# A change to a kernel

A Trainium2 kernel in Tile. Each change is traced through the code before it is run; then its result is given, and at the end why.

## The inputs

From the reference program:

~~~python
kernel_name = 'mk_adaln_d1_jaxref_r4_c5a041'
~~~

The reference program's inputs, by name, type and shape:

~~~text
L0_attn_x: float32 [16, 512, 256]
L0_attn_ln1_w: float32 [256]
L0_attn_ln1_b: float32 [256]
L0_attn_ln2_w: float32 [256]
L0_attn_ln2_b: float32 [256]
L0_attn_m1_W_in: float32 [1024, 256]
L0_attn_m1_conv_w: float32 [512, 4]
L0_attn_m1_conv_b: float32 [512]
L0_attn_m1_W_xp: float32 [144, 512]
L0_attn_m1_W_dt: float32 [512, 16]
L0_attn_m1_dt_b: float32 [512]
L0_attn_m1_A_log: float32 [512, 64]
L0_attn_m1_D: float32 [512]
L0_attn_m1_W_out: float32 [256, 512]
L0_attn_m2_W_in: float32 [1024, 256]
L0_attn_m2_conv_w: float32 [512, 4]
L0_attn_m2_conv_b: float32 [512]
L0_attn_m2_W_xp: float32 [144, 512]
L0_attn_m2_W_dt: float32 [512, 16]
L0_attn_m2_dt_b: float32 [512]
L0_attn_m2_A_log: float32 [512, 64]
L0_attn_m2_D: float32 [512]
L0_attn_m2_W_out: float32 [256, 512]
L0_ffn_w1_w: float32 [1024, 256]
L0_ffn_w1_s: float32 [1024]
L0_ffn_w2_w: float32 [1024, 256]
L0_ffn_w2_s: float32 [1024]
L0_ffn_h1_w: float32 [1024, 1024]
L0_ffn_h1_s: float32 [1024]
L0_ffn_h2_w: float32 [1024, 1024]
L0_ffn_h2_s: float32 [1024]
L0_ffn_w3_w: float32 [256, 1024]
L0_ffn_w3_s: float32 [256]
L0_c: float32 [16, 256]
L0_wmod: float32 [256, 1536]
~~~

## The kernel

This version passes the check below. Parts that the changes do not touch are left out, as marked.

~~~python
from contextlib import ExitStack
import concourse.bass as bass
import concourse.tile as tile
from concourse import mybir
from concourse._compat import with_exitstack
from concourse.masks import make_identity
F32 = mybir.dt.float32
F32R = mybir.dt.float32r
AF = mybir.ActivationFunctionType
ALU = mybir.AluOpType
PSUM = bass.MemoryType.PSUM
DRAM = bass.MemoryType.DRAM
EPS = 1e-5
LN_SET = "natural_log_exp_and_others"
LOG = []
ORDERED = (mybir.EngineType.PE, mybir.EngineType.Activation, mybir.EngineType.DVE, mybir.EngineType.Pool)
class _Timed:
    PRICE = {"V": (0.065, 1.04e-3), "S": (0.055, 0.833e-3), "G": (0.1, 2.2e-3)}
    def __init__(self, eng, name, clk):
        self.eng, self.name, self.clk = eng, name, clk
    def __getattr__(self, attr):
        fn = getattr(self.eng, attr)
        if self.name == "T":
            return fn
        def call(*args, **kw):
            if args and hasattr(args[0], "shape") and len(args[0].shape) > 1:
                n = 1
                for d in args[0].shape[1:]:
                    n *= d
                fix, per = self.PRICE[self.name]
                self.clk[self.name] += fix + per * n
            elif attr == "preload_act_table_set":
                self.clk[self.name] += 2.6
            return fn(*args, **kw)
        return call
def _check(tc, alog, ws, wr, flag):
    nc = tc.nc
    V, S, G, T = nc.vector, nc.scalar, nc.gpsimd, nc.tensor
    P = 128
    with tc.tile_pool(name="kp", bufs=1) as kp, tc.tile_pool(name="kw", bufs=3) as kw, \
            tc.tile_pool(name="kps", bufs=1, space=PSUM) as kps:
        n = len(ws)
        bad = kp.tile([P, n + 2], F32, name="kbad")
        ones = kp.tile([P, 1], F32, name="kones")
        G.memset(ones, 1.0)
        for s in range(2):
            al = kp.tile([P, 256], F32, name=f"kal{s}")
# ... lines 48 to 50 left out
        for i, w in enumerate(ws):
            t = kw.tile([P, 2048], F32, tag="kw", name=f"kw{i}")
# ... lines 53 to 56 left out
            h = kw.tile([P, 2048], F32R, tag="kh", name=f"kh{i}")
# ... lines 58 to 61 left out
        pb = kps.tile([1, n + 2], F32, name="kpb")
        T.matmul(pb, ones, bad, start=True, stop=True)
        r = kp.tile([1, n + 2], F32, name="kr")
        V.tensor_copy(r, pb)
        m = kp.tile([1, 1], F32, name="km")
# ... lines 67 to 69 left out
def adaln_mamba_kernel(tc, x, cT, wmod, lnw, w_in, convp, w_x, w_dt, alog, w_out,
                       f1, f2, fh1, fh2, f3, fs, s3, sel, bmask, half, out):
    nc = tc.nc
    with tc.tile_pool(name="fp", bufs=1) as fp, tc.tile_pool(name="wrp", bufs=1, space=DRAM) as wrp:
        flag = fp.tile([1, 1], mybir.dt.int32, name="flag")
        ws = [f1, f2, fh1[0:2], fh1[2:4], fh1[4:6], fh1[6:8], fh2[0:2], fh2[2:4], fh2[4:6], fh2[6:8], f3]
        wr = [wrp.tile([128, 2048], F32, name=f"wr{i}") for i in range(len(ws))]
# ... lines 77 to 85 left out
def _block(ctx, tc, wr, x, cT, wmod, lnw, w_in, convp, w_x, w_dt, alog, w_out,
# ... lines 87 to 89 left out
    V, S, G, T = (_Timed(e, n, clk) for e, n in ((nc.vector, "V"), (nc.scalar, "S"), (nc.gpsimd, "G"), (nc.tensor, "T")))
    dma = nc.sync.dma_start
    fast = wr is not None
    X = "f" if fast else "g"
    B, L, D = x.shape
    P = 128
    E, N = 512, 64
    NQ = 4
    NR = B // NQ
    CH = 32
    NCH = L // CH
    HALF = NCH // 2
    HID = 1024
    NM = HID // P
    WD = F32R if fast else F32
    NP = 2 if fast else 1
    ctx.enter_context(tc.manual_schedule(engines=set(ORDERED)))
    cp = ctx.enter_context(tc.tile_pool(name=X + "cp", bufs=1))
    p1 = ctx.enter_context(tc.tile_pool(name=X + "p1", bufs=1))
    p2 = ctx.enter_context(tc.tile_pool(name=X + "p2", bufs=2))
    p3 = ctx.enter_context(tc.tile_pool(name=X + "p3", bufs=3))
    ps1 = ctx.enter_context(tc.tile_pool(name=X + "ps1", bufs=1, space=PSUM))
    psw = ctx.enter_context(tc.tile_pool(name=X + "psw", bufs=1, space=PSUM))
    dr1 = ctx.enter_context(tc.tile_pool(name=X + "dr1", bufs=1, space=DRAM))
    dr4 = ctx.enter_context(tc.tile_pool(name=X + "dr4", bufs=4, space=DRAM))
    def wk(nm):
        return psw.tile([P, 512], F32, tag="wk", name=nm)
    ident = cp.tile([P, P], F32, name="ident")
    make_identity(nc, ident)
    S.preload_act_table_set(LN_SET)
    lnb = cp.tile([P, 4, D], F32, name="lnb")
    dma(lnb, lnw[None].broadcast_to([P, 4, D]))
    s3b = cp.tile([P, D], F32, name="s3b")
    dma(s3b, s3[None].broadcast_to([P, D]))
    fsb = cp.tile([P, 4, NM], F32, name="fsb")
    dma(fsb, fs)
    cvp, amat = [], []
    wdt = cp.tile([64, E], F32, name="wdt")
    for s in range(2):
        def ld(nm, src, shape):
            t_ = cp.tile(shape, F32, name=f"{nm}{s}")
            dma(t_, src)
            return t_
        dma(wdt[32 * s : 32 * s + 17], w_dt[s])
        cvp.append(ld("cvp", convp[s], [P, 6, 4]))
        na = 1 if fast else 256
        a_ = ld("amat", alog[s][:, 0:na], [P, na])
        S.activation(a_, a_, AF.Exp)
        V.tensor_scalar(a_, a_, -1.0, None, ALU.mult)
        amat.append(a_)
    hib = cp.tile([P, 2], F32, name="hib")
    dma(hib, half)
    selr = cp.tile([P, 4, 4, P], F32R, name="selr")
    for s in range(2):
        self_ = p2.tile([P, 2, 4, P], F32, tag="fw", name=f"self{s}")
        dma(self_, sel[:, 2 * s : 2 * s + 2])
        dst = selr[:, 2 * s : 2 * s + 2].rearrange("p a b c -> p (a b) c")
        src = self_.rearrange("p a b c -> p (a b) c")
        if fast:
            pa = wk(f"pa{s}")
            T.matmul(pa[:, 0:P], amat[s].broadcast_to([P, P]), ident, start=True, stop=True)
            ah = p2.tile([P, P], F32R, tag="sp", name=f"ah{s}")
            al = p1.tile([P, P], F32, tag="ll", name=f"al{s}")
            V.tensor_copy(ah, pa[:, 0:P])
            V.tensor_tensor(al, pa[:, 0:P], ah.bitcast(F32), ALU.subtract)
            V.tensor_scalar(al, al, hib[:, 1:2], None, ALU.mult)
            V.scalar_tensor_tensor(ah, ah.bitcast(F32), hib[:, 0:1], al, ALU.mult, ALU.add)
            V.tensor_tensor(dst, src, ah.bitcast(F32)[:, None, :].broadcast_to([P, 8, P]), ALU.mult)
        else:
            V.tensor_scalar(dst, src, hib[:, 0:1], None, ALU.mult)
    bm = cp.tile([P, 8, 2], F32, name="bm")
    dma(bm, bmask)
    dlo = cp.tile([64, P], F32, name="dlo")
    G.memset(dlo, 1.0)
    cst = []
    for s in range(2):
        row = []
        for i in range(2):
            t_ = cp.tile([P, NQ, 8, 32], F32, name=f"cst{s}{i}")
            G.memset(t_, 0.0)
            row.append(t_)
        cst.append(row)
    mod_d = dr1.tile([B, 6, D], F32, name="mod_d")
    ct = cp.tile([P, 2, B], F32, name="ct")
    dma(ct, cT)
    csl = cp.tile([P, 2, B], F32, name="csl")
    S.activation(csl, ct, AF.Silu)
    S.preload_act_table_set(LN_SET)
    for j in range(3):
        wm = p2.tile([P, 2, 512], F32, tag="fw", name=f"wm{j}")
        dma(wm, wmod[:, :, j * 512 : (j + 1) * 512])
        pm = wk(f"pm{j}")
        for k in range(2):
            T.matmul(pm[:B], csl[:, k, :], wm[:, k, :], start=(k == 0), stop=(k == 1))
        mo = p1.tile([B, 2, D], F32, tag="ysb", name=f"mo{j}")
        V.tensor_copy(mo, pm[:B].rearrange("p (a d) -> p a d", a=2))
        for a in range(2):
            i = 2 * j + a
            m = mo[:, a, :]
            if i in (1, 4):
                V.tensor_scalar(m, m, 1.0, None, ALU.add)
            if i in (2, 5):
                g1 = p1.tile([B, D], F32, tag="ll", name=f"g1_{i}")
                g2 = p1.tile([B, D], F32, tag="ee", name=f"g2_{i}")
                V.tensor_scalar(g1, m, 0.0, 2.0, ALU.is_ge, ALU.mult)
                V.tensor_scalar(g2, m, -1.0, None, ALU.mult)
                V.tensor_tensor(g2, m, g2, ALU.max)
                V.tensor_scalar(g2, g2, 0.25, None, ALU.max)
                V.tensor_scalar(g1, g1, -1.0, None, ALU.add)
                V.tensor_tensor(m, g1, g2, ALU.mult)
            dma(mod_d[:, i, :], m)
    mods = {}
    def mod_rows(r, a, b):
        if (r, a) not in mods:
            m = p1.tile([P, b - a, D], F32, tag=f"mod{a}", name=f"mod{r}_{a}")
            for q in range(NQ):
                dma(m[32 * q : 32 * q + 32], mod_d[NQ * r + q, a:b][None].broadcast_to([32, b - a, D]))
            mods[r, a] = m
        return mods[r, a]
    W, Q, BK, F, FD, AX, HV = "wait", "gpsimd", "bank", "fill", "filled", "table", "other table"
    xn_d, xm_d, xr_d = {}, {}, {}
    carry = {}
    ucur, dcur, bcur = {}, {}, {}
    ud_d, dd_d, bd_d, csb, gzs = {}, {}, {}, {}, {}
    ycm = {}
    ready = set()
    def g_norm(src, dst, nm):
        st = p1.tile([P, 2, 6], F32, tag="st" + nm[0], name=f"st{nm}")
        sm = p1.tile([P, 4, 2], F32, tag="sm" + nm[0], name=f"sm{nm}")
        mv = p1.tile([P, 2, 2], F32, tag="mv" + nm[0], name=f"mv{nm}")
        ve, nt, rs = sm[:, 0], sm[:, 1], sm[:, 2]
        for i in range(2):
            V.bn_stats(st[:, i], src[:, i])
        for i in range(2):
            V.bn_aggr(mv[:, i], st[:, i])
        V.tensor_scalar(ve, mv[:, :, 1], EPS, None, ALU.add)
        yield W, 1
        yield AX, 0
        S.activation(nt, ve, AF.Ln)
        S.activation(rs, nt, AF.Exp, scale=-0.5)
        yield W, 1
        V.tensor_tensor(nt, rs, rs, ALU.mult)
        V.tensor_tensor(nt, nt, ve, ALU.mult)
        V.tensor_scalar(nt, nt, -0.5, 1.5, ALU.mult, ALU.add)
        V.tensor_tensor(rs, rs, nt, ALU.mult)
        for i in range(2):
            V.tensor_scalar(dst[:, i], src[:, i], mv[:, i, 0:1], rs[:, i : i + 1], ALU.subtract, ALU.mult)
    def other_table(v, func):
        def part(a, b, back=False):
            S.activation(v[:, a:b], v[:, a:b], func)
            if back:
                S.preload_act_table_set(LN_SET)
        return [lambda: part(0, 512), lambda: part(512, 1536), lambda: part(1536, 2048, True)]
    def over2(row):
        return row[:, None, :].broadcast_to([P, 2, D])
    def tok_ap(buf, r, k):
        return buf[NQ * r : NQ * r + NQ, k * CH : (k + 1) * CH, :]
    def g_xn(r, c):
        h = p1.tile([P, 2, D], F32, tag="xta", name=f"xt{r}_{c}")
# ... lines 249 to 261 left out
        for i, k in enumerate(ks):
            d = dr1.tile([P, D], F32, tag=f"xnd{k}", name=f"xnd{r}_{k}", bufs=2)
            dma(d, h[:, i])
            xn_d[r, k] = d
    def g_prep(r, c):
        ks = (c, NCH - 1 - c)
        nm = f"{r}_{c}"
        while (r, ks[1]) not in xn_d:
            yield W, 1
        h = p1.tile([P, 2, D], F32, tag="xnp", name=f"xnl{nm}")
# ... lines 272 to 280 left out
        xT = p1.tile([P, 2, 2, P], F32, tag="xT", name=f"xT{nm}")
        S.activation(xT.rearrange("p s a b -> p (s a b)"), pt, AF.Copy)
        sil = p1.tile([P, 4, 4, P], F32, tag="sil", name=f"sil{nm}")
        def in_proj(s, hv):
            wi = p1.tile([P, 2, E], F32, tag="wi", name=f"wi{nm}_{s}{hv}")
            dma(wi, w_in[s][:, :, hv * E : (hv + 1) * E])
            yield W, 2
            yield BK, 0
            px = wk(f"px{nm}_{s}{hv}")
            for b in range(4):
                for kk in range(2):
                    T.matmul(px[:, b * P : (b + 1) * P], wi[:, kk, b * P : (b + 1) * P], xT[:, s, kk, :],
                             start=(kk == 0), stop=(kk == 1))
                    yield (F if b + kk < 4 else FD), 220
            return px
        for s in range(2):
            px = yield from in_proj(s, 0)
            xp = p1.tile([P, 4, NQ, CH + 3], F32, tag="xp", name=f"xp{nm}_{s}")
# ... lines 299 to 307 left out
            cr = p1.tile([P, 4, NQ, 3], F32, tag=f"cr{s}", name=f"cr{nm}_{s}")
# ... lines 309 to 312 left out
            ct_ = p1.tile([P, 4, NQ, CH], F32, tag="ee", name=f"ct{nm}_{s}")
# ... lines 314 to 327 left out
        def load_wx(s):
            wx = p1.tile([P, 4, 208], F32, tag="wi", name=f"wx{nm}_{s}")
            dma(wx, w_x[s])
            return wx
# ... lines 332 to 334 left out
        dts = {}
        def x_dbl(s, wx):
            xc = sil[:, s]
            yield BK, 0
            pd = wk(f"pd{nm}_{s}")
            for b in range(4):
                T.matmul(pd[0:16, P : 2 * P], wx[:, b, 192:208], xc[:, b, :], start=(b == 0), stop=(b == 3))
                yield F, 220
            for b in range(4):
                T.matmul(pd[:, 2 * P : 2 * P + N], xc[:, b, :], wx[:, b, 128:192], start=(b == 0), stop=(b == 3))
                if b == 1:
                    yield F, 220
            for b in range(4):
                T.matmul(pd[:, 0:P], wx[:, b, 0:128], xc[:, b, :], start=(b == 0), stop=(b == 3))
                yield (F if b < 3 else FD), 220
            S.activation(dlo[32 * s : 32 * s + 16, :], pd[0:16, P : 2 * P], AF.Copy)
            bh = p1.tile([P, 2, N], F32R, tag=f"bh{s}", name=f"bh{nm}_{s}")
            V.tensor_copy(bh[:, 0, :], pd[:, 2 * P : 2 * P + N])
            V.tensor_tensor(bh[:, 1, :], pd[:, 2 * P : 2 * P + N], bh[:, 0, :].bitcast(F32), ALU.subtract)
            cs = p3.tile([P, NQ, CH], F32, tag=f"cs{s}", name=f"cs{nm}_{s}")
            S.activation(cs.rearrange("p q t -> p (q t)"), pd[:, 0:P], AF.Copy)
            csb[s, c] = cs
            bd = dr4.tile([NQ, 2, CH, N], F32, tag=f"bd{s}", name=f"bd{nm}_{s}")
            for i in range(2):
                dma(bd[:, i], bh[:, i, :].bitcast(F32))
            bd_d[s, c] = bd
        def gates(s):
            gz = sil[:, 2 + s]
            gx = p1.tile([P, 4, P], F32, tag="gx", name=f"gx{nm}_{s}")
            G.tensor_tensor(gx, sil[:, s], gz, ALU.mult)
            G.tensor_tensor(gx, gx, cvp[s][:, 5, :, None].broadcast_to([P, 4, P]), ALU.mult)
            gd = dr4.tile([P, 2, 2, 4, NQ, 16], F32, tag=f"gd{s}", name=f"gd{nm}_{s}")
            for i, src in enumerate((gz, gx)):
                src = src.rearrange("p a (q t) -> p (a q) t", q=NQ)
                for hf in range(2):
                    dma(gd[:, hf, i].rearrange("p a q t -> p (a q) t"), src[:, :, 16 * hf : 16 * hf + 16])
            gzs[s, c] = gd
        def dt_in(s):
            yield BK, 0
            pdt = wk(f"pdt{nm}_{s}")
            for b in range(2):
                z = slice(256 * b, 256 * b + 256)
                T.matmul(pdt[:, z], dlo[32 * s : 32 * s + 17, :], wdt[32 * s : 32 * s + 17, z], start=True, stop=True)
                yield (F if b == 0 else FD), 430
            ee = p1.tile([P, E], F32, tag="ee", name=f"ee{nm}_{s}")
            dt = p1.tile([P, E], F32, tag=f"dt{s}", name=f"dt{nm}_{s}")
            S.activation(ee, pdt, AF.Abs)
            V.tensor_scalar(dt, pdt, 0.0, None, ALU.max)
            dts[s] = dt
            yield W, 1
            return ee
        def softplus(s, ee):
            dt = dts[s]
            yield AX, 0
            ll = p1.tile([P, E], F32, tag="ll", name=f"ll{nm}_{s}")
            S.activation(ee, ee, AF.Exp, scale=-1.0)
            S.activation(ll, ee, AF.Ln, bias=1.0)
            yield W, 1
            dd = p1.tile([P, E], F32, tag="gx", name=f"dd{nm}_{s}")
            V.tensor_scalar(dd, ee, 1.0, -1.0, ALU.add, ALU.add)
            yield W, 1
            G.tensor_tensor(ee, ee, dd, ALU.subtract)
            G.tensor_tensor(ll, ll, ee, ALU.add)
            G.tensor_tensor(dt, dt, ll, ALU.add)
        def split(src, store, n_, s):
            d = dr4.tile([NQ, 4, 2, 2, 8, 256], F32, tag=f"{n_}{s}", name=f"{n_}{nm}_{s}")
            hi = p2.tile([P, E], F32R, tag="sp", name=f"hi{n_}{nm}_{s}")
            lo = p2.tile([P, E], F32R, tag="sp", name=f"lo{n_}{nm}_{s}")
            V.tensor_copy(hi, src)
            yield W, 1
            G.tensor_tensor(lo, src, hi.bitcast(F32), ALU.subtract)
            for up, t_ in ((0, hi), (1, lo)):
                for hh in range(2):
                    dma(d[:, :, up, hh].rearrange("q o t e -> (q o) (t e)"), t_[:, hh * 256 : hh * 256 + 256].bitcast(F32))
            store[s, c] = d
        def u_mul(s):
            yield BK, 0
            pc = wk(f"pc{nm}_{s}")
            for b in range(4):
                T.transpose(pc[:, b * P : (b + 1) * P], sil[:, s, b, :], ident)
                if b == 1:
                    yield F, 220
            yield FD, 220
            uu = p1.tile([P, E], F32, tag="ll", name=f"uu{nm}_{s}")
            V.tensor_tensor(uu, pc, dts[s], ALU.mult)
            return uu
        yield from x_dbl(0, wx)
        wx = load_wx(1)
        ee = yield from dt_in(0)
        yield from softplus(0, ee)
        yield from x_dbl(1, wx)
        yield from split(dts[0], dd_d, "dd", 0)
        gates(0)
        uu = yield from u_mul(0)
        ee = yield from dt_in(1)
        yield from split(uu, ud_d, "ud", 0)
        yield W, 1
        yield from softplus(1, ee)
        gates(1)
        yield Q, 0
        yield from split(dts[1], dd_d, "dd", 1)
        uu = yield from u_mul(1)
        yield W, 2
        yield from split(uu, ud_d, "ud", 1)
        yield Q, 0
        yield W, 2
        ready.add((r, c))
    def g_oct(r, o):
        c, oo = divmod(o, 4)
        nm = f"{r}_{o}"
        u = p2.tile([P, 2, 2, 256], F32R, tag="U", name=f"U{nm}")
        d = p2.tile([P, 2, 2, 256], F32R, tag="Dr", name=f"D{nm}")
        bs = p1.tile([P, 2, 8, N], F32, tag="bs", name=f"bs{nm}")
        b = p2.tile([P, 2, 8, 2, N], F32R, tag="B", name=f"B{nm}")
        for s in range(2):
            ko = oo if s == 0 else 3 - oo
            for q in range(NQ):
                p0 = 32 * (2 * s + q // 2)
                dma(bs[p0 : p0 + 32, q % 2].rearrange("p a e -> p (a e)"),
                    bd_d[s, c][q, :, 8 * ko : 8 * ko + 8].rearrange("b t n -> b (t n)")[:, None].broadcast_to([2, 16, 8 * N]))
        for s in range(2):
            ko = oo if s == 0 else 3 - oo
            for q in range(NQ):
                p0 = 32 * (2 * s + q // 2)
                for t_, src in ((d, dd_d), (u, ud_d)):
                    blk = src[s, c][q, ko].rearrange("u h t e -> (u h t e)").rearrange("(p f) -> p f", p=16)
                    dma(t_[p0 : p0 + 32, q % 2].rearrange("p a e -> p (a e)").bitcast(F32),
                        blk[None].broadcast_to([2, 16, 512]))
        ucur[o], dcur[o], bcur[o] = u, d, b
        for s in range(2):
            ko = oo if s == 0 else 3 - oo
            k0 = 8 * ko
            par = ko % 2
            for hh in range(2):
                dst = cst[s][o % 2][64 * hh : 64 * hh + 64, :, :, :].rearrange("p q a b -> p q (a b)")
                st0 = 16 * par + hh
                dst = dst[:, :, st0 : st0 + 34 * 7 + 1 : 34]
                G.tensor_copy(dst, csb[s, c][64 * hh : 64 * hh + 64, :, k0 : k0 + 8])
        yield W, 4
        for q2 in range(2):
            G.tensor_tensor(b[:, q2], bs[:, q2][:, :, None, :].broadcast_to([P, 8, 2, N]),
                            bm[:, :, :, None].broadcast_to([P, 8, 2, N]), ALU.mult)
    def g_y(r, g, ysb):
        c, half = divmod(g, 2)
        ggs = []
        for s in range(2):
            k0 = 16 * half if s == 0 else 16 - 16 * half
            gg = p1.tile([P, 2, 4, NQ, 16], F32, tag=f"gg{s}", name=f"gg{r}_{g}_{s}")
            dma(gg, gzs[s, c][:, k0 // 16])
            ggs.append((k0, gg))
        yield W, 2
        yield BK, 0
        py = wk(f"py{r}_{g}")
# ... lines 488 to 491 left out
        for s, (k0, gg) in enumerate(ggs):
            if half == 0:
                ycm[s] = p1.tile([P, 4, NQ, CH], F32, tag=f"ycm{s}", name=f"ycm{r}_{g}_{s}")
# ... lines 495 to 506 left out
        nm = f"{r}_{c}"
        xm = p1.tile([P, 2, D], F32, tag="xm", name=f"xm{nm}")
# ... lines 509 to 513 left out
        for s in range(2):
            wo = p1.tile([P, 4, D], F32, tag="wo", name=f"wo{nm}_{s}")
# ... lines 516 to 527 left out
        if c < HALF:
            yield W, 1
            for s in range(2):
                d = dr1.tile([P, D], F32, tag=f"xmd{ks[s]}", name=f"xmd{nm}_{s}")
# ... lines 532 to 534 left out
        xn = p1.tile([P, 2, D], F32, tag="xny", name=f"xny{nm}")
# ... lines 536 to 542 left out
        xt = p1.tile([P, 2, D], F32, tag="xny", name=f"xty{nm}")
# ... lines 544 to 549 left out
        for s in range(2):
            d = dr1.tile([P, D], F32, tag=f"xrd{ks[s]}", name=f"xrd{nm}_{s}", bufs=2)
# ... lines 552 to 554 left out
    def g_ffn(r, ks):
        nm = f"{r}_{ks[0]}"
        m = mod_rows(r, 3, 6)
        xr = p1.tile([P, 2, D], F32, tag="xr", name=f"xr{nm}")
# ... lines 559 to 561 left out
        h = p1.tile([P, 2, D], F32, tag="hf", name=f"hf{nm}")
# ... lines 563 to 572 left out
        hT = p1.tile([P, NP, 2, 256], WD, tag="hT", name=f"hT{nm}")
# ... lines 574 to 580 left out
        def w_blk(li, wsrc, mm):
            if not fast:
                return wsrc[mm]
            i, n = ((0, 256), (1, 256), (2 + mm // 2, 1024), (6 + mm // 2, 1024))[li]
            m_ = mm if li < 2 else mm % 2
            return wr[i][:, n * m_ : n * m_ + n].rearrange("p (k c) -> p k c", c=P)
        def load_w(wsrc, nk, li, mm):
            w = p2.tile([P, nk, P], WD, tag="fw", name=f"fw{nm}_{li}_{mm}")
            dma(w.bitcast(F32) if fast else w, w_blk(li, wsrc, mm))
            return w
        def layer(src, wsrc, nk, li, o, mul):
            w = load_w(wsrc, nk, li, 0)
            for mm in range(NM):
# ... lines 594 to 614 left out
        def parts(o, li):
# ... lines 616 to 618 left out
            hl = p1.tile([P, 2, NM, 256], F32R, tag="ahl", name=f"hl{nm}_{li}")
# ... lines 620 to 629 left out
        o = ap_.tile([P, NM, 256], F32, tag="act", name=f"act{nm}_0")
# ... lines 631 to 637 left out
        src = yield from parts(o, 1)
        for li, wsrc in ((2, fh1), (3, fh2)):
            o = ap_.tile([P, NM, 256], F32, tag="act", name=f"act{nm}_{li}")
# ... lines 641 to 647 left out
        for hv in range(2):
            w = p2.tile([P, 4, D], WD, tag="fw", name=f"fw3{nm}_{hv}")
            dma(w.bitcast(F32) if fast else w,
                wr[10][:, 1024 * hv : 1024 * hv + 1024].rearrange("p (k c) -> p k c", c=D) if fast else f3[:, 4 * hv : 4 * hv + 4, :])
            w3.append(w)
        yield W, 2
        yield BK, 0
        pf = wk(f"p3{nm}")
        for i in range(2):
            cost = 0
            for kk in range(NM):
                for h_ in range(NP):
                    T.matmul(pf[:, i * D : i * D + D], src[:, h_, kk, i * P : (i + 1) * P], w3[kk // 4][:, kk % 4, :],
                             start=(kk == 0 and h_ == 0), stop=(kk == NM - 1 and h_ == NP - 1))
                    cost += 110 if fast else 430
                if cost >= 220 and not (i == 1 and kk == NM - 1):
                    yield F, cost
                    cost = 0
        yield FD, cost
        ot = p1.tile([P, 2, D], F32, tag="hf", name=f"ot{nm}")
        V.tensor_tensor(ot, pf.rearrange("p (i d) -> p i d", i=2), over2(s3b), ALU.mult)
        yield W, 1
        G.tensor_tensor(ot, ot, over2(m[:, 2, :]), ALU.mult)
        G.tensor_tensor(ot, ot, xr, ALU.add)
        yield Q, 0
        for i, k in enumerate(ks):
            dma(tok_ap(out, r, k), ot[:, i])
    Hs = [[ps1.tile([P, 512], F32, name=f"H{s}{i}") for i in range(2)] for s in range(2)]
    dtps = [ps1.tile([P, 2, 256], F32, name=f"dtps{i}") for i in range(2)]
    yps = ps1.tile([P, 2, 256], F32, name="yps")
    dbg = []
    queues = {"oct": [], "y": [], "xn": [], "prep": [], "ffn": []}
    state = {q: [W, 0] for q in queues}
    cur = {"own": None, "full": False, "credit": 0, "now": 0, "time": 0.0, "other": None}
    SLOT = 1.95 if fast else 2.6
    LEAD = 4 if fast else 2
    def step(qn):
        dbg.append(f" {qn}:{queues[qn][0].gi_frame.f_lineno if queues[qn][0].gi_frame else 0}")
        try:
            st, val = next(queues[qn][0])
        except StopIteration:
            queues[qn].pop(0)
            st, val = W, 0
        if st in (F, FD):
            cur["own"], cur["full"] = qn, st == FD
            state[qn] = [st, 0]
            return val
        if cur["own"] == qn:
            cur["own"], cur["full"] = None, False
        if st == Q:
            val = 1 + max(0, int((clk["G"] - cur["time"]) / SLOT + 0.7))
            st = W
        state[qn] = [st, val if st == HV else cur["now"] + val]
        return 0
    def pump_light():
        if cur["full"]:
            step(cur["own"])
        for qn in queues:
            while queues[qn] and ((state[qn][0] == W and state[qn][1] <= cur["now"])
                                  or (state[qn][0] == AX and cur["other"] is None)):
                step(qn)
    def pump_fill(budget, start=True):
        cur["credit"] = min(cur["credit"] + budget, budget)
        while cur["credit"] > 0 and not cur["full"]:
            qn = cur["own"]
            if qn is None and start:
                qn = next((n for n in queues if queues[n] and state[n][0] == BK), None)
                if qn == "ffn" and queues["prep"] and state["prep"][0] == W and state["prep"][1] <= cur["now"] + 1:
                    return
            if qn is None:
                return
            cur["credit"] -= step(qn)
    def other_step():
        qn = cur["other"]
        state[qn][1].pop(0)()
        if not state[qn][1]:
            state[qn] = [W, cur["now"] + 1]
            cur["other"] = None
    def finish_other():
        while cur["other"] is not None:
            other_step()
    def drain(names, chunk=None):
        while (any(queues[n] for n in names) or cur["own"]) and (chunk is None or chunk not in ready):
            finish_other()
            if cur["own"]:
                step(cur["own"])
            for qn in names:
                if queues[qn] and cur["own"] is None:
                    if state[qn][0] == HV:
                        cur["other"] = qn
                        finish_other()
                    step(qn)
    dA = {}
    def row(s, t):
        o, j = divmod(t, 8)
        return o, (j if s == 0 else 7 - j)
    def dt_fill(s, t, half):
        o, tk = row(s, t)
        T.matmul(dtps[half], selr[:, 2 * s + half, tk // 2, :], dcur[o][:, :, tk % 2, :], start=True, stop=True)
    def dt_exp(s, t):
        dA[s, t] = [p3.tile([P, 2, 256], F32, tag=f"dA{i}", name=f"dA{i}_{s}_{t}", bufs=LEAD + 1) for i in range(2)]
        for i, d in enumerate(dA[s, t]):
            if fast:
                S.activation(d, dtps[i], AF.Exp)
            else:
                V.tensor_tensor(d, dtps[i], amat[s][:, None, :].broadcast_to([P, 2, 256]), ALU.mult)
                S.activation(d, d, AF.Exp)
    def y_step(r, s, t, hs):
        o, tk = row(s, t)
        cw = cst[s][o % 2]
        for q in range(NQ):
            T.matmul(yps[32 * q : 32 * q + 32, s, :], cw[:, q, tk, :], hs[q // 2][:, (q % 2) * 256 : (q % 2) * 256 + 256],
                     start=(t % 16 == 0 and s == 0), stop=(t % 16 == 15), skip_group_check=True)
        if s == 1 and t % 16 == 15:
            ysb = p1.tile([P, 2, 256], F32, tag="ysb", name=f"ysb{r}_{t}")
            S.activation(ysb.rearrange("p a b -> p (a b)"), yps.rearrange("p a b -> p (a b)"), AF.Copy)
            queues["y"].append(g_y(r, t // 16, ysb))
    def nxt(r, c, n):
        c += n
        return (r, c) if c < NCH else (r + 1, c - NCH)
    queues["xn"] += [g_xn(0, 0), g_xn(0, 1)]
    queues["prep"].append(g_prep(0, 0))
    for r in range(NR):
        BG = 900 if not fast else 680
        pend = []
        late = []
        drain(["xn", "prep"], (r, 0))
        queues["oct"].append(g_oct(r, 0))
        drain(["oct"])
        for i in range(2):
            dt_fill(0, 1, i)
        done = 1
        for t in range(L):
            o, j = divmod(t, 8)
            c = t // CH
            if t % CH == 0:
                n1, n2 = nxt(r, c, 1), nxt(r, c, 2)
                if r == 0 and c == 0:
                    queues["prep"].append(g_prep(*n1))
                if n2[0] < NR:
                    if n2[1] < HALF:
                        queues["xn"].append(g_xn(*n2))
                    queues["prep"].append(g_prep(*n2))
            if j == 1 and o + 1 < L // 8:
                c1 = (o + 1) // 4
                drain(["xn", "prep"], (r, c1))
                queues["oct"].append(g_oct(r, o + 1))
            for s in range(2):
                cur["now"] += 1
                cur["time"] = max(cur["time"] + 1.87, max(clk.values()) - 1.5)
                for e_ in clk:
                    clk[e_] = max(clk[e_], cur["time"])
                o, tk = row(s, t)
                u, b = ucur[o], bcur[o]
                H = Hs[s]
                if t > 0:
                    if (s, t) not in dA: print("MISS", 2*t+s, done, cur, {q: v[0] for q, v in state.items()}, dbg)
                    for i, da in enumerate(dA.pop((s, t))):
                        V.tensor_tensor(H[i], H[i], da.rearrange("p q e -> p (q e)"), ALU.mult)
                k = 2 * t + s
                if cur["other"] is None and done >= k + LEAD - 1:
                    cur["other"] = next((n for n in queues if queues[n] and state[n][0] == HV), None)
                fills = []
                if not fast:
                    finish_other()
                if cur["other"] is not None:
                    other_step()
                else:
                    for n in range(2):
                        if done + 1 < 2 * L and done < k + LEAD and (n == 0 or clk["S"] < clk["V"] + 0.5):
                            for f in fills:
                                dt_fill(*f)
                            done += 1
                            dt_exp(done % 2, done // 2)
                            fills = [((done + 1) % 2, (done + 1) // 2, i) for i in range(2)] if done + 1 < 2 * L else []
                if len(pend) == 2:
                    y_step(r, *pend.pop(0))
                pump_fill(BG // 2, False)
                for i in range(2):
                    if fills:
                        dt_fill(*fills[i])
                    for q in (2 * i, 2 * i + 1):
                        p0 = 32 * (2 * s + i)
                        i_ = T.matmul(H[i][:, (q % 2) * 256 : (q % 2) * 256 + 256],
                                 b[p0 : p0 + 32, q % 2, tk].rearrange("p h n -> p (h n)"),
                                 u[p0 : p0 + 32, q % 2, tk % 2, :],
                                 start=(t == 0 and q % 2 == 0), stop=True, skip_group_check=True)
                LOG.append((getattr(i_, "name", None) or i_.ins.name, r, t, s, "".join(dbg))); dbg.clear()
                for l_ in late:
                    nc.vector.tensor_copy(*l_)
                late = []
                pump_light()
                hs = [p3.tile([P, 512], F32, tag=f"hs{i}", name=f"hs{i}_{r}_{t}_{s}") for i in range(2)]
                for i in range(2):
                    if clk["S"] <= clk["V"] or (i == 0 and clk["S"] < clk["V"] + 0.8):
                        S.activation(hs[i], H[i], AF.Copy)
                    else:
                        clk["V"] += 0.6
                        late.append((hs[i], H[i]))
                pump_fill(BG // 2)
                pend.append((s, t, hs))
        for l_ in late:
            V.tensor_copy(*l_)
        for p_ in pend:
            y_step(r, *p_)
    drain(list(queues))
def _layout(i):
    import numpy as np
    f = np.float32
    c = np.ascontiguousarray
    P = 128
    a = {}
# ... lines 860 to 862 left out
    a["wmod"] = c(i["L0_wmod"].reshape(2, P, -1).transpose(1, 0, 2))
    a["lnw"] = c(np.stack([i["L0_attn_ln1_w"], i["L0_attn_ln1_b"], i["L0_attn_ln2_w"], i["L0_attn_ln2_b"]]))
    def both(fn):
        return c(np.stack([fn(lambda n, m=m: i[f"L0_attn_{m}_{n}"]) for m in ("m1", "m2")]))
    a["w_in"] = both(lambda g: g("W_in").T.reshape(2, P, 1024).transpose(1, 0, 2))
    a["convp"] = both(lambda g: np.concatenate([g("conv_w").T, g("conv_b")[None], g("D")[None]]).reshape(6, 4, P).transpose(2, 0, 1))
    xp = lambda w: w.T.reshape(4, P, -1).transpose(1, 0, 2)
    a["w_x"] = both(lambda g: xp(np.concatenate([g("W_xp")[80:144]] * 2 + [g("W_xp")[16:80], g("W_xp")[0:16]])))
    a["w_dt"] = both(lambda g: np.concatenate([g("W_dt").T, g("dt_b")[None]]))
    a["alog"] = both(lambda g: g("A_log").reshape(2, 256, 64).transpose(0, 2, 1).reshape(P, 256))
    a["w_out"] = both(lambda g: g("W_out").T.reshape(4, P, 256).transpose(1, 0, 2))
# ... lines 874 to 878 left out
    a["f3"] = c(i["L0_ffn_w3_w"].T.reshape(8, P, 256).transpose(1, 0, 2))
    a["fs"] = c(np.stack([i[f"L0_ffn_{n}_s"].reshape(8, P) for n in ("w1", "w2", "h1", "h2")]).transpose(2, 0, 1))
    a["s3"] = i["L0_ffn_w3_s"]
    qd, p = np.arange(P) // 32, np.arange(P) % 32
    bp, h, t4 = p // 16, (p // 4) % 2, p % 4
    col = np.arange(P) // 64
    a["sel"] = ((qd[:, None, None, None] == np.arange(4)[None, :, None, None])
                & (t4[:, None, None, None] == np.arange(4)[None, None, :, None])
                & (h[:, None, None, None] == col[None, None, None, :])).astype(f)
    a["half"] = np.stack([bp == 0, bp == 1], 1).astype(f)
    a["bmask"] = ((t4[:, None, None] == (np.arange(8) // 2)[None, :, None])
                  & (h[:, None, None] == np.arange(2)[None, None, :])).astype(f)
    return a
_INS = ["x", "cT", "wmod", "lnw", "w_in", "convp", "w_x", "w_dt", "alog", "w_out",
        "f1", "f2", "fh1", "fh2", "f3", "fs", "s3", "sel", "bmask", "half"]
def kernel(**inputs):
    import numpy as _np
    import concourse.bacc as _bacc
    import concourse.tile as _tile
    from concourse import mybir as _mybir
    from concourse.bass_utils import run_bass_kernel_spmd as _run
    laid = _layout({k: _np.asarray(v) for k, v in inputs.items()})
    nc = _bacc.Bacc("TRN2", target_bir_lowering=False, num_devices=1)
    arrays, args = {}, []
    for name in _INS:
        a = _np.ascontiguousarray(laid[name])
        arrays[f"in_{name}_dram"] = a
        args.append(nc.dram_tensor(f"in_{name}_dram", a.shape, _mybir.dt.from_np(a.dtype), kind="ExternalInput").ap())
    args.append(nc.dram_tensor("out_0_dram", laid["x"].shape, F32, kind="ExternalOutput").ap())
# ... lines 908 to 912 left out
~~~

## The check

Each version is built for the chip and then run in the instruction-level simulator with its race detector on. The run must end, and the outputs must be finite and agree with the reference within bounds. A version can fail by a data race, a semaphore race, a deadlock, NaN or inf, wrong values, a read of memory that it has not written, or a refusal by the build. The simulator fills memory that was never written with NaN and refuses most reads of bytes that still belong to an earlier tile. Tile gives a tile its slot at its first write; tiles of one tag take their slots in the order in which the code first writes them, while other ready work may be reordered; a deadlock over slots is found when the kernel is built.

## Change 1, to the kernel above

~~~diff
--- before.py
+++ after.py
@@ -109,7 +109,7 @@
     p2 = ctx.enter_context(tc.tile_pool(name=X + "p2", bufs=2))
     p3 = ctx.enter_context(tc.tile_pool(name=X + "p3", bufs=3))
     ps1 = ctx.enter_context(tc.tile_pool(name=X + "ps1", bufs=1, space=PSUM))
-    psw = ctx.enter_context(tc.tile_pool(name=X + "psw", bufs=1, space=PSUM))
+    psw = ctx.enter_context(tc.tile_pool(name=X + "psw", bufs=2, space=PSUM))
     dr1 = ctx.enter_context(tc.tile_pool(name=X + "dr1", bufs=1, space=DRAM))
     dr4 = ctx.enter_context(tc.tile_pool(name=X + "dr4", bufs=4, space=DRAM))
     def wk(nm):
@@ -139,26 +139,28 @@
         amat.append(a_)
     hib = cp.tile([P, 2], F32, name="hib")
     dma(hib, half)
-    selr = cp.tile([P, 4, 4, P], F32R, name="selr")
-    for s in range(2):
-        self_ = p2.tile([P, 2, 4, P], F32, tag="fw", name=f"self{s}")
-        dma(self_, sel[:, 2 * s : 2 * s + 2])
-        dst = selr[:, 2 * s : 2 * s + 2].rearrange("p a b c -> p (a b) c")
-        src = self_.rearrange("p a b c -> p (a b) c")
-        if fast:
-            pa = wk(f"pa{s}")
-            T.matmul(pa[:, 0:P], amat[s].broadcast_to([P, P]), ident, start=True, stop=True)
-            ah = p2.tile([P, P], F32R, tag="sp", name=f"ah{s}")
-            al = p1.tile([P, P], F32, tag="ll", name=f"al{s}")
-            V.tensor_copy(ah, pa[:, 0:P])
-            V.tensor_tensor(al, pa[:, 0:P], ah.bitcast(F32), ALU.subtract)
-            V.tensor_scalar(al, al, hib[:, 1:2], None, ALU.mult)
-            V.scalar_tensor_tensor(ah, ah.bitcast(F32), hib[:, 0:1], al, ALU.mult, ALU.add)
-            V.tensor_tensor(dst, src, ah.bitcast(F32)[:, None, :].broadcast_to([P, 8, P]), ALU.mult)
-        else:
-            V.tensor_scalar(dst, src, hib[:, 0:1], None, ALU.mult)
+    selr = cp.tile([P, 2, 4, P], F32R, name="selr")
+    self_ = p1.tile([P, 2, 4, P], F32, tag="wi", name="self")
+    dma(self_, sel)
+    dst = selr.rearrange("p a b c -> p (a b) c")
+    src = self_.rearrange("p a b c -> p (a b) c")
+    if fast:
+        pa = wk("pa")
+        T.matmul(pa[:, 0:P], amat[1].broadcast_to([P, P]), ident, start=True, stop=True)
+        ah = p2.tile([P, P], F32R, tag="sp", name="ah")
+        al = p1.tile([P, P], F32, tag="ll", name="al")
+        V.tensor_copy(ah, pa[:, 0:P])
+        V.tensor_tensor(al, pa[:, 0:P], ah.bitcast(F32), ALU.subtract)
+        V.tensor_scalar(al, al, hib[:, 1:2], None, ALU.mult)
+        V.scalar_tensor_tensor(ah, ah.bitcast(F32), hib[:, 0:1], al, ALU.mult, ALU.add)
+        V.tensor_tensor(dst, src, ah.bitcast(F32)[:, None, :].broadcast_to([P, 8, P]), ALU.mult)
+    else:
+        V.tensor_scalar(dst, src, hib[:, 0:1], None, ALU.mult)
     bm = cp.tile([P, 8, 2], F32, name="bm")
     dma(bm, bmask)
+    drows = [cp.tile([P, 2, 2, 256], F32R, name=f"drow{i}") for i in range(2)]
+    for t_ in drows:
+        G.memset(t_[0:64].bitcast(F32), 0.0)
     dlo = cp.tile([64, P], F32, name="dlo")
     G.memset(dlo, 1.0)
     cst = []
@@ -210,7 +212,7 @@
     xn_d, xm_d, xr_d = {}, {}, {}
     carry = {}
     ucur, dcur, bcur = {}, {}, {}
-    ud_d, dd_d, bd_d, csb, gzs = {}, {}, {}, {}, {}
+    dt0_d, ud_d, dd_d, bd_d, csb, gzs = {}, {}, {}, {}, {}, {}
     ycm = {}
     ready = set()
     def g_norm(src, dst, nm):
@@ -423,7 +425,12 @@
         ee = yield from dt_in(0)
         yield from softplus(0, ee)
         yield from x_dbl(1, wx)
-        yield from split(dts[0], dd_d, "dd", 0)
+        yield Q, 0
+        d = dr4.tile([CH, 2, NQ, 256], F32, tag="dt0", name=f"dt0{nm}")
+        for hh in range(2):
+            for q in range(NQ):
+                dma(d[:, hh, q], dts[0][CH * q : CH * q + CH, 256 * hh : 256 * hh + 256])
+        dt0_d[c] = d
         gates(0)
         uu = yield from u_mul(0)
         ee = yield from dt_in(1)
@@ -443,7 +450,7 @@
         c, oo = divmod(o, 4)
         nm = f"{r}_{o}"
         u = p2.tile([P, 2, 2, 256], F32R, tag="U", name=f"U{nm}")
-        d = p2.tile([P, 2, 2, 256], F32R, tag="Dr", name=f"D{nm}")
+        d = drows[o % 2]
         bs = p1.tile([P, 2, 8, N], F32, tag="bs", name=f"bs{nm}")
         b = p2.tile([P, 2, 8, 2, N], F32R, tag="B", name=f"B{nm}")
         for s in range(2):
@@ -456,7 +463,7 @@
             ko = oo if s == 0 else 3 - oo
             for q in range(NQ):
                 p0 = 32 * (2 * s + q // 2)
-                for t_, src in ((d, dd_d), (u, ud_d)):
+                for t_, src in ((d, dd_d), (u, ud_d))[1 - s :]:
                     blk = src[s, c][q, ko].rearrange("u h t e -> (u h t e)").rearrange("(p f) -> p f", p=16)
                     dma(t_[p0 : p0 + 32, q % 2].rearrange("p a e -> p (a e)").bitcast(F32),
                         blk[None].broadcast_to([2, 16, 512]))
@@ -673,14 +680,15 @@
         for i, k in enumerate(ks):
             dma(tok_ap(out, r, k), ot[:, i])
     Hs = [[ps1.tile([P, 512], F32, name=f"H{s}{i}") for i in range(2)] for s in range(2)]
-    dtps = [ps1.tile([P, 2, 256], F32, name=f"dtps{i}") for i in range(2)]
+    dtps = ps1.tile([P, 2, 256], F32, name="dtps")
     yps = ps1.tile([P, 2, 256], F32, name="yps")
     dbg = []
     queues = {"oct": [], "y": [], "xn": [], "prep": [], "ffn": []}
     state = {q: [W, 0] for q in queues}
-    cur = {"own": None, "full": False, "credit": 0, "now": 0, "time": 0.0, "other": None}
+    cur = {"own": None, "full": [], "credit": 0, "now": 0, "time": 0.0, "other": None}
     SLOT = 1.95 if fast else 2.6
     LEAD = 4 if fast else 2
+    AHEAD = 2
     def step(qn):
         dbg.append(f" {qn}:{queues[qn][0].gi_frame.f_lineno if queues[qn][0].gi_frame else 0}")
         try:
@@ -689,31 +697,29 @@
             queues[qn].pop(0)
             st, val = W, 0
         if st in (F, FD):
-            cur["own"], cur["full"] = qn, st == FD
+            cur["own"] = qn if st == F else None
+            if st == FD:
+                cur["full"].append(qn)
             state[qn] = [st, 0]
             return val
-        if cur["own"] == qn:
-            cur["own"], cur["full"] = None, False
         if st == Q:
             val = 1 + max(0, int((clk["G"] - cur["time"]) / SLOT + 0.7))
             st = W
         state[qn] = [st, val if st == HV else cur["now"] + val]
         return 0
+    def evacuate():
+        while cur["full"]:
+            step(cur["full"].pop(0))
     def pump_light():
-        if cur["full"]:
-            step(cur["own"])
+        evacuate()
         for qn in queues:
             while queues[qn] and ((state[qn][0] == W and state[qn][1] <= cur["now"])
                                   or (state[qn][0] == AX and cur["other"] is None)):
                 step(qn)
-    def pump_fill(budget, start=True):
+    def pump_fill(budget):
         cur["credit"] = min(cur["credit"] + budget, budget)
-        while cur["credit"] > 0 and not cur["full"]:
-            qn = cur["own"]
-            if qn is None and start:
-                qn = next((n for n in queues if queues[n] and state[n][0] == BK), None)
-                if qn == "ffn" and queues["prep"] and state["prep"][0] == W and state["prep"][1] <= cur["now"] + 1:
-                    return
+        while cur["credit"] > 0 and len(cur["full"]) < 2:
+            qn = cur["own"] or next((n for n in queues if queues[n] and state[n][0] == BK), None)
             if qn is None:
                 return
             cur["credit"] -= step(qn)
@@ -727,31 +733,51 @@
         while cur["other"] is not None:
             other_step()
     def drain(names, chunk=None):
-        while (any(queues[n] for n in names) or cur["own"]) and (chunk is None or chunk not in ready):
-            finish_other()
-            if cur["own"]:
-                step(cur["own"])
+        finish_other()
+        evacuate()
+        while cur["own"]:
+            step(cur["own"])
+            evacuate()
+        while any(queues[n] for n in names) and (chunk is None or chunk not in ready):
             for qn in names:
-                if queues[qn] and cur["own"] is None:
+                if queues[qn]:
                     if state[qn][0] == HV:
                         cur["other"] = qn
                         finish_other()
                     step(qn)
-    dA = {}
+                    while state[qn][0] == F:
+                        step(qn)
+                    evacuate()
+    dA, dA0 = {}, {}
     def row(s, t):
         o, j = divmod(t, 8)
         return o, (j if s == 0 else 7 - j)
-    def dt_fill(s, t, half):
-        o, tk = row(s, t)
-        T.matmul(dtps[half], selr[:, 2 * s + half, tk // 2, :], dcur[o][:, :, tk % 2, :], start=True, stop=True)
-    def dt_exp(s, t):
-        dA[s, t] = [p3.tile([P, 2, 256], F32, tag=f"dA{i}", name=f"dA{i}_{s}_{t}", bufs=LEAD + 1) for i in range(2)]
-        for i, d in enumerate(dA[s, t]):
-            if fast:
-                S.activation(d, dtps[i], AF.Exp)
-            else:
-                V.tensor_tensor(d, dtps[i], amat[s][:, None, :].broadcast_to([P, 2, 256]), ALU.mult)
-                S.activation(d, d, AF.Exp)
+    def dt_load(t):
+        c, k = divmod(t, CH)
+        d = p3.tile([P, NQ, 256], F32, tag="dA0", name=f"dA0_{t}", bufs=(LEAD + AHEAD) // 2 + 1)
+        for hh in range(2):
+            dma(d[64 * hh : 64 * hh + 64].rearrange("p q e -> p (q e)"),
+                dt0_d[c][k, hh].rearrange("q e -> (q e)")[None].broadcast_to([64, NQ * 256]))
+        dA[0, t] = [d[:, 0:2], d[:, 2:4]]
+        dA0[t] = d
+    def dt_fill(t, half):
+        o, tk = row(1, t)
+        T.matmul(dtps, selr[:, half, tk // 2, :], dcur[o][:, :, tk % 2, :], start=True, stop=True)
+    def dt_exp0(t):
+        d = dA0.pop(t)
+        if fast:
+            S.activation(d, d, AF.Exp, scale=amat[0][:, 0:1])
+        else:
+            V.tensor_tensor(d, d, amat[0][:, None, :].broadcast_to([P, NQ, 256]), ALU.mult)
+            S.activation(d, d, AF.Exp)
+    def dt_exp1(t, half):
+        d = p3.tile([P, 2, 256], F32, tag=f"dA1{half}", name=f"dA1{half}_{t}", bufs=LEAD // 2 + 1)
+        dA.setdefault((1, t), []).append(d)
+        if fast:
+            S.activation(d, dtps, AF.Exp)
+        else:
+            V.tensor_tensor(d, dtps, amat[1][:, None, :].broadcast_to([P, 2, 256]), ALU.mult)
+            S.activation(d, d, AF.Exp)
     def y_step(r, s, t, hs):
         o, tk = row(s, t)
         cw = cst[s][o % 2]
@@ -774,9 +800,11 @@
         drain(["xn", "prep"], (r, 0))
         queues["oct"].append(g_oct(r, 0))
         drain(["oct"])
-        for i in range(2):
-            dt_fill(0, 1, i)
-        done = 1
+        for t in range(1, 1 + (LEAD + AHEAD) // 2):
+            dt_load(t)
+        loaded = (LEAD + AHEAD) // 2
+        dt_fill(1, 0)
+        done, half0 = 1, None
         for t in range(L):
             o, j = divmod(t, 8)
             c = t // CH
@@ -807,25 +835,34 @@
                 k = 2 * t + s
                 if cur["other"] is None and done >= k + LEAD - 1:
                     cur["other"] = next((n for n in queues if queues[n] and state[n][0] == HV), None)
-                fills = []
                 if not fast:
                     finish_other()
+                half1 = None
                 if cur["other"] is not None:
                     other_step()
                 else:
                     for n in range(2):
                         if done + 1 < 2 * L and done < k + LEAD and (n == 0 or clk["S"] < clk["V"] + 0.5):
-                            for f in fills:
-                                dt_fill(*f)
+                            if done % 2 == 0 and half1 is not None:
+                                break
                             done += 1
-                            dt_exp(done % 2, done // 2)
-                            fills = [((done + 1) % 2, (done + 1) // 2, i) for i in range(2)] if done + 1 < 2 * L else []
+                            if done % 2 == 0:
+                                dt_exp0(done // 2)
+                            else:
+                                half1 = done // 2
+                                dt_exp1(half1, 0)
+                while loaded + 1 < L and 2 * (loaded + 1) <= k + LEAD + AHEAD and (loaded + 1) // CH in dt0_d:
+                    loaded += 1
+                    dt_load(loaded)
                 if len(pend) == 2:
                     y_step(r, *pend.pop(0))
-                pump_fill(BG // 2, False)
+                pump_fill(BG // 2)
+                if half0 is not None:
+                    dt_fill(half0, 0)
+                    half0 = None
+                if half1 is not None:
+                    dt_fill(half1, 1)
                 for i in range(2):
-                    if fills:
-                        dt_fill(*fills[i])
                     for q in (2 * i, 2 * i + 1):
                         p0 = 32 * (2 * s + i)
                         i_ = T.matmul(H[i][:, (q % 2) * 256 : (q % 2) * 256 + 256],
@@ -844,6 +881,10 @@
                     else:
                         clk["V"] += 0.6
                         late.append((hs[i], H[i]))
+                if half1 is not None:
+                    dt_exp1(half1, 1)
+                    if half1 + 1 < L:
+                        half0 = half1 + 1
                 pump_fill(BG // 2)
                 pend.append((s, t, hs))
         for l_ in late:
@@ -882,7 +923,7 @@
     qd, p = np.arange(P) // 32, np.arange(P) % 32
     bp, h, t4 = p // 16, (p // 4) % 2, p % 4
     col = np.arange(P) // 64
-    a["sel"] = ((qd[:, None, None, None] == np.arange(4)[None, :, None, None])
+    a["sel"] = ((qd[:, None, None, None] == np.arange(2, 4)[None, :, None, None])
                 & (t4[:, None, None, None] == np.arange(4)[None, None, :, None])
                 & (h[:, None, None, None] == col[None, None, None, :])).astype(f)
     a["half"] = np.stack([bp == 0, bp == 1], 1).astype(f)
~~~

### Trace

1. Hunks in order.
 - `psw` goes from `bufs=1` to `bufs=2`: tag "wk", one PSUM bank more.
 - `selr` shrinks to `[P, 2, 4, P]`; `self_` moves to tag "wi"; only `amat[1]` goes through `pa`.
 - Two fixed tiles `drows` appear, with partitions 0 to 63 zeroed on G.
 - `dt0_d` is added; `split(dts[0], dd_d, ...)` becomes DMAs into a `dr4` tile, tag "dt0".
 - `g_oct` takes `drows[o % 2]` and loads `dd_d` for s=1 only.
 - `dtps` becomes one tile; `cur["full"]` becomes a list; `step`, `pump_fill` and `drain` are rewritten.
 - `dt_load`, `dt_fill(t, half)`, `dt_exp0` and `dt_exp1` replace the old pair; new tags are dA10 and dA11.
 - The main loop uses `half1` and `half0` to order fills against exponentials.
 - The `sel` array keeps quadrants 2 and 3.

2. PSUM banks. A [P,512] F32 tile is 2 KiB, one bank. There are four `Hs`, one `dtps`, one `yps` and two "wk": 8 banks, the count the Trainium skill gives. That fits exactly.

3. `sel` and `selr`. The old code read `selr[:, 2 * s + half]`; for s=1 this is quadrant 2+half, and `np.arange(2, 4)` gives the same at index `half`. The array is (128,2,4,128), matching `self_`: 1024 F32, 4 KiB, the same size as `wi`. Could zero weights in rows 0 to 63 meet NaN there? `G.memset(t_[0:64].bitcast(F32), 0.0)` writes those rows, and the s=1 loads use `p0 = 32 * (2 + q // 2)`, so 64 to 127 are filled. All contracted rows are written. The bitcast matches the existing DMA writes into F32R tiles; how the builder regards a memset there is not printed.

4. `dt0_d` data. `dts[0]` has partition 32q+t; `d[:, hh, q]` takes rows `CH*q` to `CH*q+32` and columns of half hh. `dt_load` broadcasts `dt0_d[c][k, hh]`, 1024 values, to 64 partitions, giving `[P, NQ, 256]`; partition 64hh+n then holds the dt of half hh, as H does. `amat[0][:, 0:1]` is the per-partition scale. Consistent.

5. Is a stale `dt0_d[c]` from the previous r used? The load of t=32 needs 64 <= k+6, so k=58, t=29. The `drain(["xn", "prep"], (r, c1))` at j=1 of o=3 runs at t=25, so chunk 1 of this r is stored first. At the start of r, the drain to (r, 0) precedes loads of t=1..3. Closed.

6. Slots of dA0: fast, 4 buffers. Loads 1,2,3, then t=4 at k=2; t=5 needs k=4, and slot of t=1 was consumed by V at k=2. dA1x: three slots; with `done <= k+4` at most two pending odd values plus the one in use. No cycle over slots here.

7. "wk" with two slots: `own` holds at most one partial tile, and `len(cur["full"]) < 2` bounds the complete ones. With one full and one being filled, both slots are used; a third starts only after `evacuate`. `drain` evacuates after each step. The left-out `layer` yields in the same protocol as far as is visible; nothing closes against it. SBUF: selr saves 4 KiB, Dr and drows cancel, dA goes from 20 KiB to 16+12 KiB; net growth 4 KiB, total not formable.

8. Main loop, the single `dtps`. Order inside an iteration is:
 `dt_exp1(half1, 0)` in the exponential loop; then `pump_fill`; then `dt_fill(half0, 0)`; then `dt_fill(half1, 1)`; after H matmuls, `dt_exp1(half1, 1)` and `half0 = half1 + 1`.
So the half-0 fill for m+1 is issued in the iteration after m was handled, and after that iteration's exponential loop. Question: can an iteration handle odd m+1 directly after one that handled m? Then `dt_exp1(m+1, 0)` would read `dtps` while it holds (m, half 1).

9. Slow branch, LEAD=2. At k=0 done=1→2; the second trip needs 2<2, refused. At k=1 2→3, then 3<3 refused. `finish_other()` empties the other-table work. One increment per iteration, so odd values fall on alternate iterations: exp at k=1, fill at k=2, exp at k=3. Correct.

10. Fast branch, LEAD=4. At k=0 done=1 and the ceiling is `done < k + 4`, so two increments are allowed when `clk["S"] < clk["V"] + 0.5`. The guard is `if done % 2 == 0 and half1 is not None: break`; it looks only at `half1` of the same iteration and never at `half0`.
Take an iteration starting with done even, for example done=2 at k=1. Trip n=0: done=3, `half1=1`, `dt_exp1(1, 0)`; S grows by 0.055+512*0.833e-3 = 0.482. Trip n=1: done is odd, no break, 3<5; if S and V stood level, 0.482 < 0.5 holds, so done=4 and `dt_exp0(2)`. The iteration ends with `dt_fill(1, 1)`, `dt_exp1(1, 1)`, `half0=2`.
At k=2, n=0: 4<6, `half1` is None, done=5, `dt_exp1(2, 0)` runs. The last write of `dtps` is `dt_fill(1, 1)`. Only afterwards come `dt_fill(2, 0)` and at once `dt_fill(2, 1)` over it.
The half-0 decay of t=2, s=1 is thus exp of the dt of t=1, quadrants 2 and 3 of q.

11. Is level S and V realistic? `clk[e_] = max(clk[e_], cur["time"])` lifts laggards to one floor each iteration; with G in front, at k=0 and k=1 (t=0, no V multiply) S and V sit on that floor together. The other entry also fails: an iteration doing even then odd (k=0: 2, 3) followed by another double (k=1: 4, 5) handles m=1 and m=2 back to back.

12. Can the run avoid doubles? With single increments done stays k+1 at the start of each iteration, and `done >= k + LEAD - 1` never admits other-table work. When such work is admitted it takes three iterations without increments, so done falls from k+3 to k+3 at k+3 and must be regained by doubles. A double starting with an odd value always breaks the next iteration, since n=0 is unconditional there. Only an even-start double followed by a single escapes; the threshold 0.5 favours the odd start (0.482) over the even start (0.908). Over hundreds of steps per r an avoidance is implausible.

13. Does anything stop it earlier? The stale read is of written, finite PSUM, and Tile orders exp after the earlier fill and the next fill after exp, so no race, NaN or hang arises. The wrong decay multiplies half of the state of one direction, and all later steps inherit it.

14. Weighing: banks, layouts, dt0 staging and slots close. The fault is the exponential reading `dtps` before `dt_fill(half0, 0)`, on the fast branch, provided that the left-out flag selects it. The forecast is finite but wrong outputs; a pass would need the clocks never to double on an odd value.

Verdict before the run: it gives wrong values (chance of passing: 17 in 100).

### Result

The version passed the check.

## Why change 1 passed

A near version read memory that it had not written, or went out of bounds:

~~~text
RuntimeError: Attempt to read data for sbuf tensor D0_0_654 (id: 120) accessed memory that's partially uninitialized
~~~

From that version to this one:

~~~diff
--- before.py
+++ after.py
@@ -159,4 +159,7 @@
     bm = cp.tile([P, 8, 2], F32, name="bm")
     dma(bm, bmask)
+    drows = [cp.tile([P, 2, 2, 256], F32R, name=f"drow{i}") for i in range(2)]
+    for t_ in drows:
+        G.memset(t_[0:64].bitcast(F32), 0.0)
     dlo = cp.tile([64, P], F32, name="dlo")
     G.memset(dlo, 1.0)
@@ -448,5 +451,5 @@
         nm = f"{r}_{o}"
         u = p2.tile([P, 2, 2, 256], F32R, tag="U", name=f"U{nm}")
-        d = p2.tile([P, 2, 2, 256], F32R, tag="Dr", name=f"D{nm}")
+        d = drows[o % 2]
         bs = p1.tile([P, 2, 8, N], F32, tag="bs", name=f"bs{nm}")
         b = p2.tile([P, 2, 8, 2, N], F32R, tag="B", name=f"B{nm}")
~~~

The near version's message settles one place. `D0_0` is the name `f"D{nm}"` gives for r=0, o=0. The change loads `dd_d` only for s=1, through `((d, dd_d), (u, ud_d))[1 - s :]`, so only partitions 64 to 127 of `d` are written. `dt_fill` still contracts all 128 partitions of `dcur[o][:, :, tk % 2, :]`. Its first use, `dt_fill(1, 0)`, therefore read 64 unwritten partitions. The zero rows of `selr` do not help: the operand is still read.

The two hunks cure this. `drows` are fixed tiles, and `G.memset(t_[0:64].bitcast(F32), 0.0)` writes those rows once. Later loads touch only `p0 = 32 * (2 * s + q // 2)` with s=1, so the zeros persist, and `d = drows[o % 2]` keeps the alternation of the former two slots. The rule, that every contracted operand byte of a plain matmul like this one must have been written, comes from the check and the message.

The `dtps` order is not explained as firmly. On the printed code, `dt_exp1(m+1, 0)` can precede `dt_fill(m+1, 0)` if odd steps fall in adjacent iterations. The pass means that the inputs take the slow branch, where the order of step 9 holds, that the clocks avoid this, or that its effect stays within bounds; no run printed here tells which.

On a chip. No chip run of this version is shown, and a pass in the simulator leaves that open.

The trace in hindsight. Steps 10 to 12 carried the wrong forecast. They assumed S and V level at `clk["S"] < clk["V"] + 0.5` and called avoidance "implausible" without clock values; step 13 assumed that any stale decay would exceed the bounds. Neither was computed. The printed prices show that an odd-first double needs S below V+0.018, and an even-first one S below V-0.408, before the first exponential. An unsafe pair is thus conditional, not certain on every schedule.

The guard `if done % 2 == 0 and half1 is not None: break` never fires with two trips, a fact the trace came near but did not state. Step 12 is also garbled: three iterations without increments take a lead of three to zero. Single increments then still supply every step; doubles are needed only to admit further other-table work in the loop. Its "always breaks the next iteration" is false: when an odd-first double brings the next iteration's lead to three and other-table work waits, that iteration runs `other_step()` and no exponential, so `dt_fill(half0, 0)` comes in time. Other-table work can also finish through `drain`.

Step 3 did close the near version's fault correctly, naming the zeroed rows and the s=1 loads. The ordering concern it ranked above this remains in the passing code.

To carry over. When a change stops loading part of a matmul operand and relies on zero weights there, check that the unloaded partitions are still written before the first read and stay untouched afterwards. A reuse order that depends on modelled clocks is only a possible fault until those clocks are worked out.
